# A change to a kernel

A Trainium2 kernel in Tile for eight cores. Each change is traced through the code before it is run; then its result is given, and at the end why.

## The inputs

From the reference program:

~~~python
kernel_name = 'mk_xattn_seq_d1_seqx_r4_d6b856'
~~~

The reference program's inputs, by name, type and shape, before any split over the cores:

~~~text
x: bfloat16 [16, 256, 320]
ctx_2048: bfloat16 [16, 256, 512]
fside_Bx4x4_0: bfloat16 [16, 4, 4]
L0_xattn_w_q: bfloat16 [320, 320]
L0_xattn_w_k: bfloat16 [512, 320]
L0_xattn_w_v: bfloat16 [512, 320]
L0_xattn_w_k_ip: bfloat16 [512, 320]
L0_xattn_w_v_ip: bfloat16 [512, 320]
L0_xattn_w_out: bfloat16 [320, 320]
L0_xattn_b_out: bfloat16 [320]
~~~

## The kernel

This version passes the check below.

~~~python
import numpy as np
from concourse import bass, mybir
from concourse.libnrt import PhysicalAddress, get_fabric, logical_to_physical_core_id
BF = mybir.dt.bfloat16
F32 = mybir.dt.float32
ALU = mybir.AluOpType
ACT = mybir.ActivationFunctionType
ET = mybir.EngineType
CH = [(0, 128), (128, 96), (224, 96)]
PAIR = [(0, 0), (0, 1), (0, 2), (0, 3), (1, 0), (1, 1), (1, 2), (2, 0), (2, 1), (2, 2)]
SHIFT = 16.0
LIMIT = 2.0**105
LOADS = """
tb ctx0a x0 ctx0b wq wk tf wki wv bo wvi x1 ctx1 wo
""".split()
ORDER = """
w2560 T00 X0 eT00:ACT T01 eX0 eT01 w159 Q00 K00a MC eQ00:ACT Q02 eK00a Q01 eQ02 S0 MA eQ01:ACT K00b MO E0 K01
eK00b V01 eK01 V00 eV01:ACT V02 eV00:ACT MP eV02 S1 S2 ME E1 X1 T10 eX1 K02 E2 M1_1_2:Pool eT10 Q10 eK02 Q11
S3 eQ10 M2_0_2:Pool eQ11:ACT M2_2_3 S6 E3 Q12 T11 eQ12 V10 E6 M3_0_2 eT11 S5 P100 E5 K10 M6_0_3 R10 S4 eK10
eV10:ACT S7 M5_1_2:Pool E4 V12 A10 M5_0_1 D10 K11 eV12 E7 S8 M4_0_3:Pool eK11 K12 E8 S9 eK12 P000 M7_0_2:Pool
P010 R00 E9 M8_0_3 S10 P011 A00 V11 E10 R01 M9_0_2 S11 A01 P110 eV11 E11 P111 M10_0_3:Pool D01 S12 D00 R11 OT0
A11 E12 P200 S13 eO0 P201 D11 M11_0_2:Pool OM0 R20 E13 A20 OT1 M12_0_3 S14 P210 eO1 eo0:ACT M13_0_2 E14 P211
OM1 D20 R21 A21 S15 P300 eo1:ACT D21 M14_0_3 P301 E15 OT2 P310 R30 OM3x eO2 P311 A30 OM2 M15_0_2 R31 P320 P321
A31 eo2:ACT R32 OT31 OT30 A32 eO30 OT32 eO31 OM30 eO32 OM31 OM32 eo30:ACT eo31
"""
def input_shard_spec():
    ax = ("core_a", "core_b", "hbm")
    return {"x": (ax, None, None), "ctx_2048": (ax, None, None), "fside_Bx4x4_0": (ax, None, None)}
def tables():
    import ml_dtypes
    r = np.arange(128)
    tb = np.zeros((128, 130), np.float32)
    tb[:, 0:128] = np.eye(128)
    tb[:, 128] = r >= 120
    sel = np.zeros((8, 2, 128), np.float32)
    for b in range(2):
        for m in range(4):
            sel[b * 4 + m, b, 120:124] = 1.0
            sel[b * 4 + m, b, 124 + m] = 1.0
    tf = np.zeros((128, 24), np.float32)
    tf[:, 0:16] = np.linspace(0.0, 1.0, 16, dtype=np.float32)
    tf[120:124, 16], tf[124:128, 16] = -1.0, 1.0
    tf[0:120, 17], tf[120:124, 17], tf[124:128, 17] = -1.0, -0.5, 0.5
    tf[:, 18] = r >= 120
    tf[:, 19] = (r // 16) % 2 == 0
    tf[:, 20] = (r // 16) % 2 == 1
    bf = ml_dtypes.bfloat16
    return tb.astype(bf), sel.reshape(8, 256).astype(bf), tf
def bc(ap, axis, n):
    v = ap.unsqueeze(axis)
    shape = list(v.shape)
    shape[axis] = n
    return v.broadcast_to(shape)
def phys(logical):
    return PhysicalAddress.from_phys(logical_to_physical_core_id(logical, 0, trn_type="TRN2"))
def kernel(tc, ins, outs):
    nc = tc.nc
    x, ctx, bbox = ins["x"], ins["ctx_2048"], ins["fside_Bx4x4_0"]
    wq, wk, wv = ins["L0_xattn_w_q"], ins["L0_xattn_w_k"], ins["L0_xattn_w_v"]
    wki, wvi, wo, bo = ins["L0_xattn_w_k_ip"], ins["L0_xattn_w_v_ip"], ins["L0_xattn_w_out"], ins["L0_xattn_b_out"]
    out = outs[0]
    tb_np, sel_np, tf_np = tables()
    tb_d = nc.inline_tensor(tb_np, name="ctb")
    sel_d = nc.inline_tensor(sel_np, name="csel")
    tf_d = nc.inline_tensor(tf_np, name="ctf")
    everyone = {ET.PE, ET.Activation, ET.DVE, ET.Pool, ET.SP}
    with (
        tc.sbuf_pool(name="cst", bufs=1) as cp,
        tc.sbuf_pool(name="wrk", bufs=2) as wp,
        tc.psum_pool(name="ps", bufs=1) as sp,
        tc.psum_pool(name="pm", bufs=3) as mp,
    ):
        recv = cp.tile([128, 4, 8, 320], BF, name="recv")
        flags = cp.tile([128, 8, 8], BF, name="flags")
        every = cp.tile([128, 8, 1280], BF, name="every")
        with tc.collective(replica_groups=[list(range(8))], shared_outs=[recv[:], flags[:], every[:]], sems=6) as cc:
            with tc.manual_schedule(engines=everyone):
                st = compute(tc, nc, cp, wp, sp, mp, x, ctx, bbox, wq, wk, wv, wki, wvi, wo, bo, tb_d, sel_d, tf_d)
            gather(tc, nc, cc, recv, st["ot"], out)
            bad = any_out_of_range(nc, cc, cp, mp, st["good"], st["ones"], flags)
            with tc.If(bad != 0):
                recompute(tc, nc, cc, cp, wp, sp, mp, st, every, out)
def gather(tc, nc, cc, recv, ots, out):
    fabric = get_fabric()
    for arm in tc.SwitchCoreId([ET.Pool, ET.SP], n=128):
        rank = arm.logical % 8
        root = phys(arm.logical - rank)
        if rank == 0:
            total = 0
            for r in range(1, 8):
                pa = phys(arm.logical + r)
                total += bin(fabric.get_dma_mask(pa.rid, int(pa.se_id), arm.pa.rid, int(arm.pa.se_id))).count("1")
            cc.wait_entry_barrier(synchronizes=[recv[:]])
            for u in range(4):
                b, qt = divmod(u, 2)
                dst = out.rearrange("(r b) (t p) d -> b t p r d", b=2, p=128)[b, qt]
                nc.sync.dma_start(out=dst[:, 0, :], in_=ots[u][:])
                cc.wait_inc(cc.sems[u], total, acquire=[recv[:, u]])
                nc.sync.dma_start(out=dst[:, 1:8, :], in_=recv[:, u, 1:8, :])
        else:
            mask = fabric.get_dma_mask(arm.pa.rid, int(arm.pa.se_id), root.rid, int(root.se_id))
            for u in range(4):
                cc.remote_dma(
                    recv[:, u, rank, :],
                    ots[u][:],
                    remote_sem=cc.sems[u],
                    pid=root.pnc,
                    routing_id=root.rid,
                    dma_engine_mask=mask,
                )
def in_range(nc, cp, R):
    t1 = cp.tile([128, 160], F32, name="in_lo")
    t2 = cp.tile([128, 160], F32, name="in_both")
    one = cp.tile([128, 1], BF, name="in_row")
    mine = cp.tile([128, 8], BF, name="flag")
    r = R[:].rearrange("p u s h -> p (u s h)")
    nc.vector.tensor_scalar(out=t1[:], in0=r, scalar1=1.0 / LIMIT, scalar2=None, op0=ALU.is_ge)
    nc.vector.scalar_tensor_tensor(out=t2[:], in0=r, scalar=LIMIT, in1=t1[:], op0=ALU.is_le, op1=ALU.mult)
    nc.vector.tensor_reduce(out=one[:], in_=t2[:], op=ALU.min, axis=mybir.AxisListType.X)
    nc.vector.tensor_copy(out=mine[:], in_=one[:].broadcast_to([128, 8]))
    return mine
def any_out_of_range(nc, cc, cp, mp, mine, ones, every):
    red = cp.tile([128, 1], BF, name="flag_all")
    flag = cp.tile([1, 1], mybir.dt.int32, name="bad")
    cc.remote_dma_broadcast_einops(every[:], mine[:], remote_sem=cc.sems[4], repeat="R p f -> S p R f")
    cc.wait_inc(cc.sems[4], 16, acquire=[every[:]])
    nc.vector.tensor_reduce(
        out=red[:], in_=every[:].rearrange("p r f -> p (r f)"), op=ALU.min, axis=mybir.AxisListType.X
    )
    ps = mp.tile([1, 1], F32, name="good", tag="m")
    nc.tensor.matmul(ps[:], lhsT=red[:], rhs=ones[:], start=True, stop=True)
    nc.vector.tensor_scalar(out=flag[:], in0=ps[:], scalar1=127.5, scalar2=None, op0=ALU.is_lt)
    return nc.values_load(flag[0:1, 0:1], min_val=0, max_val=1)
def recompute(tc, nc, cc, cp, wp, sp, mp, st, every, out):
    X = mybir.AxisListType.X
    K, Q, V0, V1, M01, ident, x_s, wo_s = [st[k] for k in ("K", "Q", "V0", "V1", "M01", "ident", "x_s", "wo_s")]
    K2 = cp.tile([128, 3, 4, 512], BF, name="K2")
    Q2 = cp.tile([128, 3, 512], BF, name="Q2")
    V2 = cp.tile([128, 4, 3, 320], BF, name="V2")
    M2 = cp.tile([128, 512], BF, name="M2")
    x2 = cp.tile([128, 4, 320], F32, name="x2")
    o2 = cp.tile([128, 4, 320], BF, name="o2")
    nc.gpsimd.tensor_copy(out=M2[96:128], in_=M01[96:128].rearrange("p b q -> p (b q)"))
    for b in range(2):
        us = slice(2 * b, 2 * b + 2)
        for c, (_, rows) in enumerate(CH):
            nc.gpsimd.tensor_copy(
                out=K2[0:rows, c, us], in_=bc(K[c][b][0:rows].rearrange("p a k -> p (a k)"), 1, 2)
            )
            nc.gpsimd.tensor_copy(out=Q2[0:rows, c, 256 * b : 256 * b + 256], in_=Q[c][b][0:rows])
        for k, v in enumerate((V0[b][:, :, 0:16], V1[b][:, :, 0:16], V1[b][:, :, 17:33])):
            nc.gpsimd.tensor_copy(
                out=V2[:, us, k].rearrange("p u (h d) -> p u h d", d=16), in_=bc(v, 1, 2)
            )
        nc.gpsimd.tensor_copy(out=x2[:, us], in_=x_s[b][:, :, 0:320])
    with tc.For_i(0, 4, 1) as u:
        Ku = wp.tile([128, 3, 512], BF, name="Ku")
        Qu = wp.tile([128, 3, 128], BF, name="Qu")
        Vu = wp.tile([128, 3, 320], BF, name="Vu")
        Mu = wp.tile([128, 128], BF, name="Mu")
        for rows, c in ((128, slice(0, 1)), (96, slice(1, 3))):
            nc.gpsimd.tensor_copy(
                out=Ku[0:rows, c], in_=K2[0:rows, c, bass.ds(u, 1)].rearrange("p c o k -> p (c o) k")
            )
            nc.gpsimd.tensor_copy(out=Qu[0:rows, c], in_=Q2[0:rows, c, bass.ds(u * 128, 128)])
        nc.gpsimd.tensor_copy(out=Vu[:], in_=V2[:, bass.ds(u, 1)].rearrange("p o j f -> p (o j) f"))
        nc.gpsimd.tensor_copy(out=Mu[96:128], in_=M2[96:128, bass.ds(u * 128, 128)])
        pm = mp.tile([128, 32], BF, name="pm2", tag="m")
        nc.tensor.transpose(pm[:], Mu[96:128], ident[96:128, 96:128])
        neg = wp.tile([128, 8], F32, name="neg")
        nc.vector.tensor_scalar(
            out=neg[:], in0=pm[:, 24:32], scalar1=1.0, scalar2=10000.0, op0=ALU.subtract, op1=ALU.mult
        )
        po = sp.tile([128, 2, 512], F32, name="po2", tag="s2")
        for g in range(0, 20, 4):
            ps = sp.tile([128, 3, 512], F32, name="ps2", tag="s3")
            psv = ps[:, 0:2].rearrange("p a (j k) -> p (a j) k", j=2)
            for h in range(g, g + 4):
                c, p = PAIR[h // 2]
                r = slice(32 * p, 32 * p + 32)
                nc.tensor.matmul(psv[:, h - g], lhsT=Qu[r, c], rhs=Ku[r, c, 256 * (h % 2) : 256 * (h % 2) + 256], start=True, stop=True)
            s = wp.tile([128, 4, 256], F32, name="s_")
            nc.vector.tensor_scalar(out=s[:], in0=psv, scalar1=0.25, scalar2=None, op0=ALU.mult)
            ip = s[:, :, 248:256]
            nc.vector.tensor_tensor(out=ip, in0=ip, in1=bc(neg[:], 1, 4), op=ALU.add)
            mx = wp.tile([128, 2, 4], F32, name="mx")
            sm = wp.tile([128, 2, 4], F32, name="sm")
            pb = wp.tile([128, 4, 256], BF, name="pb")
            segs = (slice(0, 248), slice(248, 256))
            for k, seg in enumerate(segs):
                v = s[:, :, seg]
                n = seg.stop - seg.start
                nc.vector.tensor_reduce(out=mx[:, k], in_=v, op=ALU.max, axis=X)
                nc.vector.tensor_tensor(out=v, in0=v, in1=bc(mx[:, k], 2, n), op=ALU.subtract)
            nc.scalar.activation(out=s[:], in_=s[:], func=ACT.Exp)
            for k, seg in enumerate(segs):
                nc.vector.tensor_reduce(out=sm[:, k], in_=s[:, :, seg], op=ALU.add, axis=X)
            nc.vector.reciprocal(out=sm[:], in_=sm[:])
            for k, seg in enumerate(segs):
                n = seg.stop - seg.start
                nc.vector.tensor_tensor(out=pb[:, :, seg], in0=s[:, :, seg], in1=bc(sm[:, k], 2, n), op=ALU.mult)
            pt = mp.tile([128, 4, 2, 128], BF, name="pt2", tag="m")
            pT = wp.tile([128, 4, 2, 128], BF, name="pT")
            for j in range(4):
                for k in range(2):
                    nc.tensor.transpose(pt[:, j, k], pb[:, j, k * 128 : k * 128 + 128], ident)
            nc.vector.tensor_copy(out=pT[:], in_=pt[:])
            for h in range(g, g + 4):
                f = slice(16 * h, 16 * h + 16)
                for k in range(3):
                    nc.tensor.matmul(
                        po[:, 0, f], lhsT=pT[:, h - g, min(k, 1)], rhs=Vu[:, k, f], start=k == 0, stop=k == 2
                    )
        a = wp.tile([128, 320], BF, name="slow_at")
        nc.vector.tensor_copy(out=a[:], in_=po[:, 0, 0:320])
        pt = mp.tile([128, 3, 128], BF, name="ptt2", tag="m")
        aT = wp.tile([128, 3, 128], BF, name="slow_aT")
        pf = mp.tile([128, 320], F32, name="pf2", tag="m")
        nc.gpsimd.memset(aT[96:97, 2, :], 1.0)
        for c, (f0, rows) in enumerate(CH):
            nc.tensor.transpose(pt[0:rows, c, :], a[:, f0 : f0 + rows], ident)
            nc.vector.tensor_copy(out=aT[0:rows, c], in_=pt[0:rows, c])
        for c, rows in enumerate((128, 96, 97)):
            nc.tensor.matmul(pf[:], lhsT=aT[0:rows, c], rhs=wo_s[0:rows, c], start=c == 0, stop=c == 2)
        nc.vector.tensor_tensor(
            out=o2[:, bass.ds(u, 1)], in0=bc(pf[:], 1, 1), in1=x2[:, bass.ds(u, 1)], op=ALU.add
        )
    cc.remote_dma_broadcast_einops(
        every[:], o2[:].rearrange("p u d -> p (u d)"), remote_sem=cc.sems[5], repeat="R p f -> S p R f"
    )
    cc.wait_inc(cc.sems[5], 16, acquire=[every[:]])
    for u in range(4):
        b, qt = divmod(u, 2)
        dst = out.rearrange("(r b) (t p) d -> b t p r d", b=2, p=128)[b, qt]
        nc.sync.dma_start(out=dst, in_=every[:].rearrange("p r (u d) -> p u r d", u=4)[:, u])
def compute(tc, nc, cp, wp, sp, mp, x, ctx, bbox, wq, wk, wv, wki, wvi, wo, bo, tb_d, sel_d, tf_d):
    tb = cp.tile([128, 130], BF, name="tb")
    sel = cp.tile([128, 2, 128], BF, name="sel")
    tf = cp.tile([128, 24], F32, name="tf")
    bb = cp.tile([8, 4], BF, name="bb")
    ctx_s = [cp.tile([128, 2, 512], BF, name=f"ctx{b}") for b in range(2)]
    x_s = [cp.tile([128, 2, 384], BF, name=f"x{b}") for b in range(2)]
    wk_s, wv_s, wvi_s = [cp.tile([128, 4, 320], BF, name=n) for n in ("wk_s", "wv_s", "wvi_s")]
    wki_s = cp.tile([128, 4, 352], BF, name="wki_s")
    wq_s = cp.tile([128, 3, 320], BF, name="wq_s")
    wo_s = cp.tile([128, 3, 320], BF, name="wo_s")
    zero = cp.tile([128, 512], BF, name="zero")
    junk = cp.tile([128, 1], F32, name="junk")
    ones = cp.tile([128, 1], BF, name="ones")
    cT = [cp.tile([128, 4, 256], BF, name=f"cT{b}") for b in range(2)]
    xT = [cp.tile([128, 3, 256], BF, name=f"xT{b}") for b in range(2)]
    K = [[cp.tile([128, 2, 256], BF, name=f"K{c}{b}") for b in range(2)] for c in range(3)]
    Q = [[cp.tile([128, 256], BF, name=f"Q{c}{b}") for b in range(2)] for c in range(3)]
    V0 = [cp.tile([128, 20, 17], BF, name=f"V0{b}") for b in range(2)]
    V1 = [cp.tile([128, 20, 34], BF, name=f"V1{b}") for b in range(2)]
    M01 = cp.tile([128, 2, 256], BF, name="M01")
    ot = [cp.tile([128, 320], BF, name=f"ot{u}") for u in range(4)]
    R = cp.tile([128, 4, 2, 20], F32, name="R")
    aT = [cp.tile([128, 3, 128], BF, name=f"aT{u}") for u in range(4)]
    ident = tb[:, 0:128]
    def w512(w):
        return w[:, :].rearrange("(c p) d -> p c d", p=128)
    ge = cp.tile([8, 2, 16], F32, name="ge")
    le = cp.tile([8, 2, 16], F32, name="le")
    inside = cp.tile([128, 16, 16], BF, name="inside")
    def full(t):
        return lambda e, w: e.dma_start(out=t, in_=w512(w))
    nc.vector.memset(sel[:], 0.0)
    for name in LOADS:
        if name == "tb":
            nc.scalar.dma_start(out=tb[:], in_=tb_d[:, :])
            nc.scalar.dma_start(out=wq_s[0:64, 2, :], in_=wq[256:320, :])
        elif name in ("ctx0a", "ctx0b"):
            t = name == "ctx0b"
            nc.sync.dma_start(out=ctx_s[0][:, int(t), :], in_=ctx[0, 128 * t : 128 * t + 128, :])
        elif name == "ctx1":
            nc.sync.dma_start(out=ctx_s[1][:], in_=ctx[1].rearrange("(t p) c -> p t c", p=128))
        elif name in ("x0", "x1"):
            b = int(name[1])
            nc.sync.dma_start(out=x_s[b][:, :, 0:320], in_=x[b].rearrange("(t p) c -> p t c", p=128))
        elif name == "wq":
            nc.sync.dma_start(out=wq_s[:, 0:2, :], in_=wq[0:256, :].rearrange("(c p) d -> p c d", p=128))
        elif name == "wo":
            nc.sync.dma_start(out=wo_s[:, 0, :], in_=wo[0:128, :])
            nc.sync.dma_start(out=wo_s[0:96, 1:3, :], in_=wo[128:320, :].rearrange("(c p) d -> p c d", p=96))
        elif name == "bo":
            nc.sync.dma_start(out=wo_s[96:97, 2, :], in_=bo[:].unsqueeze(0))
        elif name == "tf":
            nc.gpsimd.dma_start(out=tf[:], in_=tf_d[:, :])
            nc.gpsimd.dma_start(out=bb[:], in_=bbox[:, :, :].rearrange("b m c -> (b m) c"))
            nc.gpsimd.dma_start(out=sel[0:8].rearrange("k b r -> k (b r)"), in_=sel_d[:, :])
        else:
            t, w = {"wk": (wk_s, wk), "wki": (wki_s, wki), "wv": (wv_s, wv), "wvi": (wvi_s, wvi)}[name]
            nc.sync.dma_start(out=t[:, :, 0:320], in_=w512(w))
    nc.vector.memset(zero[:], 0.0)
    nc.vector.memset(ones[:], 1.0)
    nc.vector.memset(junk[:], 0.0)
    for u in range(4):
        nc.vector.memset(aT[u][96:97, 2, :], 1.0)
    nc.scalar.activation(out=junk[:], in_=junk[:], func=ACT.Exp, bias=-SHIFT, scale=0.25)
    nc.vector.memset(wq_s[64:128, 2, :], 0.0)
    for b in range(2):
        nc.vector.memset(x_s[b][:, :, 320:384], 0.0)
    nc.vector.memset(inside[:], 0.0)
    nc.vector.memset(wki_s[:, :, 320:352], 0.0)
    for b in range(2):
        nc.gpsimd.memset(V0[b][:, :, 16], 1.0)
        nc.gpsimd.memset(V1[b][:], 0.0)
        nc.gpsimd.memset(V1[b][0:120, :, 16], 1.0)
        nc.gpsimd.tensor_copy(out=V1[b][96:128, :, 33], in_=tb[96:128, 128:129].broadcast_to([32, 20]))
    live = {}
    steps = {}
    def step(name):
        def put(f):
            steps[name] = f
            return f
        return put
    def misc(name, shape, dt=F32):
        live[name] = mp.tile(shape, dt, name=name[:2], tag="m")
        return live[name]
    def copy(eng, o, i):
        if eng == "ACT":
            nc.scalar.activation(out=o, in_=i, func=ACT.Copy)
        else:
            nc.vector.tensor_copy(out=o, in_=i)
    first = (
        [(0, "k", 0), (1, "k", 0), (2, "k", 0)],
        [(3, "k", 0), (0, "k", 1)],
        [(1, "k", 1), (2, "k", 1), (3, "k", 1)],
        [(4, "q", 0), (5, "q", 0)],
        [(6, "q", 0), (7, "q", 0), (8, "q", 0)],
        [(9, "q", 0), (4, "q", 1)],
        [(5, "q", 1), (6, "q", 1), (7, "q", 1)],
        [(8, "q", 1), (9, "q", 1)],
    )
    second = [[(p, "q", qt) for p in ps] for qt in range(2) for ps in ((0, 1, 2), (3, 4), (5, 6, 7), (8, 9))]
    groups = [(0, banks) for banks in first] + [(1, banks) for banks in second]
    PT = {}
    where = {}
    PARTS = {u: [(0, 8), (8, 20)] for u in range(3)}
    PARTS[3] = [(0, 8), (8, 14), (14, 20)]
    PAIRS = {u: [[(0, 1, 2, 3)], [(4, 5, 6, 7), (8, 9)]] for u in range(2)}
    PAIRS[2] = [[(0, 1, 2), (3,)], [(4, 5, 6, 7), (8, 9)]]
    PAIRS[3] = [[(0, 1, 2), (3,)], [(4,), (5, 6)], [(7,), (8, 9)]]
    at = [wp.tile([128, 320], BF, name=f"at{u}", bufs=1) for u in range(4)]
    def tok_T(b, t):
        @step(f"T{b}{t}")
        def _(eng):
            p = misc(f"T{b}{t}", [128, 4, 128], BF)
            for i in range(4):
                nc.tensor.transpose(p[:, i, :], ctx_s[b][:, t, i * 128 : (i + 1) * 128], ident)
        @step(f"eT{b}{t}")
        def _(eng):
            copy(eng, cT[b][:, :, t * 128 : t * 128 + 128], live.pop(f"T{b}{t}")[:])
    def x_T(b):
        @step(f"X{b}")
        def _(eng):
            p = misc(f"X{b}", [128, 3, 256], BF)
            for i in range(3):
                for t in range(2):
                    nc.tensor.transpose(
                        p[:, i, t * 128 : t * 128 + 128], x_s[b][:, t, i * 128 : i * 128 + 128], ident
                    )
        @step(f"eX{b}")
        def _(eng):
            copy(eng, xT[b][:], live.pop(f"X{b}")[:])
    def k_proj(name, b, c, lo, hi):
        f0, rows = CH[c]
        @step(name)
        def _(eng):
            pk = misc(name, [128, 256])
            for i in range(4):
                m = min(hi, 248)
                nc.tensor.matmul(
                    pk[0:rows, lo:m], lhsT=wk_s[:, i, f0 : f0 + rows], rhs=cT[b][:, i, lo:m], start=i == 0, stop=i == 3
                )
            if hi > 248:
                for i in range(4):
                    nc.tensor.matmul(
                        pk[:, 248:256], lhsT=wki_s[:, i, f0 : f0 + 128], rhs=cT[b][:, i, 248:256], start=i == 0, stop=i == 3
                    )
        @step("e" + name)
        def _(eng):
            nc.vector.tensor_tensor(
                out=K[c][b][0:rows, :, lo:hi],
                in0=bc(live.pop(name)[0:rows, lo:hi], 1, 2),
                in1=bc(tf[0:rows, 19:21], 2, hi - lo),
                op=ALU.mult,
            )
    def q_proj(b, c):
        f0, rows = CH[c]
        @step(f"Q{b}{c}")
        def _(eng):
            pq = misc(f"Q{b}{c}", [128, 256])
            for i in range(3):
                nc.tensor.matmul(
                    pq[0:rows, :], lhsT=wq_s[:, i, f0 : f0 + rows], rhs=xT[b][:, i, :], start=i == 0, stop=i == 2
                )
        @step(f"eQ{b}{c}")
        def _(eng):
            copy(eng, Q[c][b][0:rows, :], live.pop(f"Q{b}{c}")[0:rows, :])
    def v_proj(b, j):
        @step(f"V{b}{j}")
        def _(eng):
            pv = misc(f"V{b}{j}", [128, 320])
            t = min(j, 1)
            for i in range(4):
                nc.tensor.matmul(
                    pv[:],
                    lhsT=cT[b][:, i, t * 128 : t * 128 + 128],
                    rhs=(wvi_s if j == 2 else wv_s)[:, i, :],
                    start=i == 0,
                    stop=i == 3,
                )
        @step(f"eV{b}{j}")
        def _(eng):
            pv = live.pop(f"V{b}{j}")[:].rearrange("p (h d) -> p h d", d=16)
            if j == 0:
                copy(eng, V0[b][:, :, 0:16], pv)
            elif j == 1:
                copy(eng, V1[b][0:120, :, 0:16], pv[0:120])
            else:
                nc.vector.tensor_scalar(
                    out=V1[b][96:128, :, 17:33], in0=pv[96:128], scalar1=tf[96:128, 18:19], scalar2=None, op0=ALU.mult
                )
    @step("MC")
    def _(eng):
        g = bc(tf[0:8, 0:16], 1, 2)
        nc.vector.tensor_tensor(out=ge[:], in0=g, in1=bc(bb[:, 0:2], 2, 16), op=ALU.is_ge)
        nc.vector.tensor_tensor(out=le[:], in0=g, in1=bc(bb[:, 2:4], 2, 16), op=ALU.is_le)
    @step("MA")
    def _(eng):
        nc.vector.tensor_tensor(out=ge[:], in0=ge[:], in1=le[:], op=ALU.mult)
    @step("MO")
    def _(eng):
        nc.vector.tensor_tensor(out=inside[0:8], in0=bc(ge[:, 0], 1, 16), in1=bc(ge[:, 1], 2, 16), op=ALU.mult)
    @step("MP")
    def _(eng):
        pm = misc("MP", [128, 2, 256])
        for b in range(2):
            nc.tensor.matmul(
                pm[:, b, :], lhsT=sel[:, b, :], rhs=inside[:].rearrange("k y x -> k (y x)"), start=True, stop=True
            )
    @step("ME")
    def _(eng):
        nc.vector.tensor_scalar(
            out=M01[96:128],
            in0=live.pop("MP")[96:128],
            scalar1=tf[96:128, 16:17],
            scalar2=tf[96:128, 17:18],
            op0=ALU.mult,
            op1=ALU.is_ge,
        )
    def attention(g):
        b, banks = groups[g]
        n = len(banks)
        @step(f"S{g}")
        def _(eng):
            ps = sp.tile([128, n, 512], F32, name=f"ps{n}", tag=f"s{n}")
            live[f"S{g}"] = ps
            for z in range(4):
                for i, (pr, kind, j) in enumerate(banks):
                    c, p = PAIR[pr]
                    r = slice(32 * p, 32 * p + 32)
                    if kind == "k":
                        if z > 1:
                            continue
                        kt, par, q0, w = j, z, 0, 256
                    else:
                        kt, par, q0, w = z // 2, z % 2, j * 128, 128
                    nc.tensor.matmul(
                        ps[:, i, z * w : z * w + w],
                        lhsT=K[c][b][r, par, kt * 128 : kt * 128 + 128],
                        rhs=Q[c][b][r, q0 : q0 + w],
                        start=True,
                        stop=True,
                    )
        @step(f"E{g}")
        def _(eng):
            pt = cp.tile([128, n, 512], BF, name=f"PT{g}")
            PT[g] = pt
            nc.scalar.activation(
                out=pt[:].rearrange("p a q -> p (a q)"),
                in_=live.pop(f"S{g}")[:].rearrange("p a q -> p (a q)"),
                func=ACT.Exp,
                bias=-SHIFT,
                scale=0.25,
            )
            for i, (pr, kind, j) in enumerate(banks):
                for par in range(2):
                    for z in range(2):
                        if kind == "k":
                            where[b, 2 * pr + par, j, z] = (pt, i, par * 256 + z * 128)
                        else:
                            where[b, 2 * pr + par, z, j] = (pt, i, z * 256 + par * 128)
        def mask(lo, hi):
            @step(f"M{g}_{lo}_{hi}")
            def _(eng):
                kind, j = banks[lo][1:]
                if kind == "k":
                    v = PT[g][96:128, lo:hi].rearrange("p i (a q) -> p (i a) q", a=2)
                    m = bc(M01[96:128, b, :], 1, 2 * (hi - lo))
                else:
                    v = PT[g][96:128, lo:hi, 256:512].rearrange("p i (a q) -> p i a q", a=2)
                    m = bc(bc(M01[96:128, b, j * 128 : j * 128 + 128], 1, 2), 1, hi - lo)
                (nc.gpsimd if eng == "Pool" else nc.vector).tensor_tensor(out=v, in0=v, in1=m, op=ALU.mult)
        for lo in range(n):
            for hi in range(lo + 1, n + 1):
                mask(lo, hi)
    def unit(u):
        b, qt = divmod(u, 2)
        parts = []
        def part(k):
            h0, h1 = PARTS[u][k]
            n = h1 - h0
            def pv(z):
                @step(f"P{u}{k}{z}")
                def _(eng):
                    t = misc(f"P{u}{k}", [128, 12, 34]) if z == 0 else live[f"P{u}{k}"]
                    for h in [2 * pr + par for pr in PAIRS[u][k][z] for par in range(2)]:
                        for kt in (1, 0):
                            pt, i, off = where[b, h, kt, qt]
                            nc.tensor.matmul(
                                t[:, h - h0, 0 : 34 if kt else 17],
                                lhsT=pt[:, i, off : off + 128],
                                rhs=(V1 if kt else V0)[b][:, h, :],
                                start=kt == 1,
                                stop=kt == 0,
                            )
            for z in range(len(PAIRS[u][k])):
                pv(z)
            a = wp.tile([128, 2, n, 16], BF, name=f"a{u}{k}", bufs=1)
            def view():
                return live[f"P{u}{k}"][:, 0:n, :].rearrange("p h (s d) -> p s h d", s=2)
            r = R[:, u, :, h0:h1]
            @step(f"R{u}{k}")
            def _(eng):
                nc.vector.reciprocal(out=r, in_=view()[:, :, :, 16])
            @step(f"A{u}{k}")
            def _(eng):
                nc.vector.tensor_tensor(out=a[:], in0=view()[:, :, :, 0:16], in1=bc(r, 3, 16), op=ALU.mult)
                live.pop(f"P{u}{k}")
            if u == 3:
                parts.append(a)
                return
            @step(f"D{u}{k}")
            def _(eng):
                nc.vector.tensor_tensor(
                    out=at[u][:, 16 * h0 : 16 * h1].rearrange("p (h d) -> p h d", d=16),
                    in0=a[:, 0],
                    in1=a[:, 1],
                    op=ALU.add,
                )
        for k in range(len(PARTS[u])):
            part(k)
        def start(psum):
            nc.tensor.matmul(psum, lhsT=ident, rhs=x_s[b][:, qt, 0:320], start=True, stop=False)
        def oproj(psum, c):
            rows = 97 if c == 2 else CH[c][1]
            nc.tensor.matmul(psum, lhsT=aT[u][0:rows, c], rhs=wo_s[0:rows, c], start=False, stop=c == 2)
        if u < 3:
            @step(f"OT{u}")
            def _(eng):
                pt = misc(f"OT{u}", [128, 3, 128], BF)
                for c, (f0, rows) in enumerate(CH):
                    nc.tensor.transpose(pt[0:rows, c, :], at[u][:, f0 : f0 + rows], ident)
            @step(f"eO{u}")
            def _(eng):
                pt = live.pop(f"OT{u}")
                copy(eng, aT[u][:, 0], pt[:, 0])
                copy(eng, aT[u][0:96, 1:3], pt[0:96, 1:3])
            @step(f"OM{u}")
            def _(eng):
                po = misc(f"OM{u}", [128, 320])
                start(po[:])
                for c in range(3):
                    oproj(po[:], c)
            @step(f"eo{u}")
            def _(eng):
                copy(eng, ot[u][:], live.pop(f"OM{u}")[:])
            return
        def back(c):
            rows = CH[c][1]
            @step(f"OT3{c}")
            def _(eng):
                pt = misc(f"OT3{c}", [128, 128])
                for k in range(2):
                    nc.tensor.matmul(
                        pt[0:rows],
                        lhsT=parts[c][:, k].rearrange("p h d -> p (h d)"),
                        rhs=ident,
                        start=k == 0,
                        stop=k == 1,
                    )
            @step(f"eO3{c}")
            def _(eng):
                copy(eng, aT[3][0:rows, c], live.pop(f"OT3{c}")[0:rows])
            @step(f"OM3{c}")
            def _(eng):
                oproj(live["OM3"], c)
        for c in range(3):
            back(c)
        @step("OM3x")
        def _(eng):
            live["OM3"] = sp.tile([128, 3, 512], F32, name="end", tag="s3")[:, 0, 0:320]
            start(live["OM3"])
        for k in range(2):
            @step(f"eo3{k}")
            def _(eng, k=k):
                f = slice(0, 176) if k == 0 else slice(176, 320)
                copy("DVE" if k else "ACT", ot[3][:, f], live["OM3"][:, f])
    for b in range(2):
        for t in range(2):
            tok_T(b, t)
        x_T(b)
        for c in range(3):
            if b or c:
                k_proj(f"K{b}{c}", b, c, 0, 256)
            q_proj(b, c)
            v_proj(b, c)
    k_proj("K00a", 0, 0, 0, 128)
    k_proj("K00b", 0, 0, 128, 256)
    for g in range(16):
        attention(g)
    for u in range(4):
        unit(u)
    pw = sp.tile([128, 3, 512], F32, name="warm", tag="s3")
    def warm(cols):
        while cols > 0:
            n = min(cols, 512)
            nc.tensor.matmul(pw[:, 0, 0:n], lhsT=zero[:, 0:128], rhs=zero[:, 0:n], start=True, stop=True)
            cols -= n
    for name in ORDER.split():
        if name[0] == "w":
            warm(int(name[1:]))
        else:
            name, _, eng = name.partition(":")
            steps[name](eng)
    good = in_range(nc, cp, R)
    return dict(ot=ot, good=good, ones=ones, K=K, Q=Q, V0=V0, V1=V1, M01=M01, ident=ident, x_s=x_s, wo_s=wo_s)
~~~

## The check

Each version is built for the chip and then run in the instruction-level simulator with its race detector on. The run must end, and the outputs must be finite and agree with the reference within bounds. A version can fail by a data race, a semaphore race, a deadlock, NaN or inf, wrong values, a read of memory that it has not written, or a refusal by the build. The simulator fills memory that was never written with NaN and refuses most reads of bytes that still belong to an earlier tile. Tile gives a tile its slot at its first write; tiles of one tag take their slots in the order in which the code first writes them, while other ready work may be reordered; a deadlock over slots is found when the kernel is built. The race detector takes semaphore waits and drains, with what follows from them, as order. Queue order serves between TensorE's matmuls and transposes, except in the row-tile case below; on another engine it does not order a compute instruction's write after an earlier compute instruction's read, whatever the distance. It also counts as data races, when nothing orders them, two engines on one PSUM bank and 32-partition quadrant, reads included; two matmuls from different row tiles of one tiling mode into one bank and quadrant; and two Pool instructions in which different Q7 cores both read or both write the same 16 partitions, the cores being counted from each operand's start partition. A wait on an engine's compute instruction covers its earlier compute instructions. Most reads of SBUF or PSUM bytes last written under another tensor's name are refused, padding included.

## Change 1, to the kernel above

~~~diff
--- before.py
+++ after.py
@@ -9,19 +9,21 @@
 CH = [(0, 128), (128, 96), (224, 96)]
 PAIR = [(0, 0), (0, 1), (0, 2), (0, 3), (1, 0), (1, 1), (1, 2), (2, 0), (2, 1), (2, 2)]
 SHIFT = 16.0
+IP0 = (120, 112)
+PE_ADDS_X = (2, 3)
 LIMIT = 2.0**105
 LOADS = """
-tb ctx0a x0 ctx0b wq wk tf wki wv bo wvi x1 ctx1 wo
+tb ctx0a x0 ctx0b wk tf wq wki wv bo wvi ctx1 wo x1
 """.split()
 ORDER = """
-w2560 T00 X0 eT00:ACT T01 eX0 eT01 w159 Q00 K00a MC eQ00:ACT Q02 eK00a Q01 eQ02 S0 MA eQ01:ACT K00b MO E0 K01
-eK00b V01 eK01 V00 eV01:ACT V02 eV00:ACT MP eV02 S1 S2 ME E1 X1 T10 eX1 K02 E2 M1_1_2:Pool eT10 Q10 eK02 Q11
-S3 eQ10 M2_0_2:Pool eQ11:ACT M2_2_3 S6 E3 Q12 T11 eQ12 V10 E6 M3_0_2 eT11 S5 P100 E5 K10 M6_0_3 R10 S4 eK10
-eV10:ACT S7 M5_1_2:Pool E4 V12 A10 M5_0_1 D10 K11 eV12 E7 S8 M4_0_3:Pool eK11 K12 E8 S9 eK12 P000 M7_0_2:Pool
-P010 R00 E9 M8_0_3 S10 P011 A00 V11 E10 R01 M9_0_2 S11 A01 P110 eV11 E11 P111 M10_0_3:Pool D01 S12 D00 R11 OT0
-A11 E12 P200 S13 eO0 P201 D11 M11_0_2:Pool OM0 R20 E13 A20 OT1 M12_0_3 S14 P210 eO1 eo0:ACT M13_0_2 E14 P211
-OM1 D20 R21 A21 S15 P300 eo1:ACT D21 M14_0_3 P301 E15 OT2 P310 R30 OM3x eO2 P311 A30 OM2 M15_0_2 R31 P320 P321
-A31 eo2:ACT R32 OT31 OT30 A32 eO30 OT32 eO31 OM30 eO32 OM31 OM32 eo30:ACT eo31
+w2560 T00 X0 eT00 T01 eX0 eT01:ACT K01a MC K02a eK01a Q01 eK02a Q02 eQ01:ACT MA Q00 MO cI0 eQ02:ACT K02b eQ00
+S3 eK02b S2 E3 K00a V00 xb0 eK00a V01 E2 eV00 xb1 K00b eV01 K01b eK00b S1 eK01b S4 E1 T11 MP eT11 X1 E4 ME S5
+cI1 VI eX1 T10 E5 eV02 M4_2_3:Pool S6 Q10 eT10 eV12 E6 V10 M4_0_2:Pool M5_0_2 Q11 eV10 S7 eQ10:ACT M6_0_2 S0
+eQ11:ACT K12 E7 M6_2_3:Pool Q12 eK12 E0 K10 eQ12 M7_0_2:Pool K11 eK10 S15 eK11 S8 E15 P000 P010 R00 E8 P011
+A00 M15_0_2:Pool S9 R01 P100 D00 A01 P110 R10 E9 D01 M8_0_3:Pool P111 A10 S10 R11 OT0 D10 E10 A11 V11 eO0 S11
+M9_0_2:Pool D11 eV11 OM0 E11 M10_0_3 P200 eo0 S12 P201 M11_0_2 E12 OT1 P210 R20 eO1 P211 A20 S13 R21 OM1 D20
+E13 A21 S14 M12_0_3 E14 D21 P300 M13_0_2 OT2 eo1 P301 eO2 P310 R30 OM2 M14_0_3 A30 P311 eo2:ACT OM3x P320 R31
+P321 OT30 A31 R32 eO30:ACT OT31 A32 eO31:ACT OM30 OT32 OM31 eO32 OM32 eo3:ACT
 """
 def input_shard_spec():
     ax = ("core_a", "core_b", "hbm")
@@ -29,21 +31,25 @@
 def tables():
     import ml_dtypes
     r = np.arange(128)
-    tb = np.zeros((128, 130), np.float32)
+    tb = np.zeros((128, 132), np.float32)
     tb[:, 0:128] = np.eye(128)
-    tb[:, 128] = r >= 120
     sel = np.zeros((8, 2, 128), np.float32)
+    tf = np.zeros((128, 26), np.float32)
+    tf[:, 0:16] = np.linspace(0.0, 1.0, 16, dtype=np.float32)
+    tf[:, 24] = (r // 16) % 2 == 0
+    tf[:, 25] = (r // 16) % 2 == 1
     for b in range(2):
+        i0 = IP0[b]
+        ip = (r >= i0) & (r < i0 + 8)
+        tb[:, 128 + b], tb[:, 130 + b] = ip, ~ip
+        sel[b * 4 : b * 4 + 4, b, i0 : i0 + 4] = 1.0
         for m in range(4):
-            sel[b * 4 + m, b, 120:124] = 1.0
-            sel[b * 4 + m, b, 124 + m] = 1.0
-    tf = np.zeros((128, 24), np.float32)
-    tf[:, 0:16] = np.linspace(0.0, 1.0, 16, dtype=np.float32)
-    tf[120:124, 16], tf[124:128, 16] = -1.0, 1.0
-    tf[0:120, 17], tf[120:124, 17], tf[124:128, 17] = -1.0, -0.5, 0.5
-    tf[:, 18] = r >= 120
-    tf[:, 19] = (r // 16) % 2 == 0
-    tf[:, 20] = (r // 16) % 2 == 1
+            sel[b * 4 + m, b, i0 + 4 + m] = 1.0
+        scale, least, is_ip, is_text = tf[:, 16 + 4 * b : 20 + 4 * b].T
+        least[:] = -1.0
+        scale[i0 : i0 + 4], least[i0 : i0 + 4] = -1.0, -0.5
+        scale[i0 + 4 : i0 + 8], least[i0 + 4 : i0 + 8] = 1.0, 0.5
+        is_ip[:], is_text[:] = ip, ~ip
     bf = ml_dtypes.bfloat16
     return tb.astype(bf), sel.reshape(8, 256).astype(bf), tf
 def bc(ap, axis, n):
@@ -140,18 +146,25 @@
     M2 = cp.tile([128, 512], BF, name="M2")
     x2 = cp.tile([128, 4, 320], F32, name="x2")
     o2 = cp.tile([128, 4, 320], BF, name="o2")
-    nc.gpsimd.tensor_copy(out=M2[96:128], in_=M01[96:128].rearrange("p b q -> p (b q)"))
+    V1s = cp.tile([128, 20, 34], BF, name="V1s")
+    swap = ((0, 0, 112), (120, 112, 8), (112, 120, 8))
+    for src, dst, n in swap:
+        nc.sync.dma_start(out=V1s[dst : dst + n], in_=V1[1][src : src + n])
+    nc.gpsimd.tensor_copy(out=M2[96:128, 0:256], in_=M01[96:128, 0])
+    nc.gpsimd.tensor_copy(out=M2[96:128, 256:512], in_=M01[96:128, 1])
+    nc.sync.dma_start(out=M2[120:128, 256:512], in_=M01[112:120, 1])
     for b in range(2):
         us = slice(2 * b, 2 * b + 2)
         for c, (_, rows) in enumerate(CH):
-            nc.gpsimd.tensor_copy(
-                out=K2[0:rows, c, us], in_=bc(K[c][b][0:rows].rearrange("p a k -> p (a k)"), 1, 2)
-            )
+            k2 = K2[0:rows, c, us].rearrange("p u (a k) -> p u a k", a=2)
+            for src, dst, n in ((0, 0, 256),) if b == 0 else ((0, 0, 240), (248, 240, 8), (240, 248, 8)):
+                nc.gpsimd.tensor_copy(
+                    out=k2[:, :, :, dst : dst + n], in_=bc(K[c][b][0:rows, :, src : src + n], 1, 2)
+                )
             nc.gpsimd.tensor_copy(out=Q2[0:rows, c, 256 * b : 256 * b + 256], in_=Q[c][b][0:rows])
-        for k, v in enumerate((V0[b][:, :, 0:16], V1[b][:, :, 0:16], V1[b][:, :, 17:33])):
-            nc.gpsimd.tensor_copy(
-                out=V2[:, us, k].rearrange("p u (h d) -> p u h d", d=16), in_=bc(v, 1, 2)
-            )
+        v1 = V1s if b else V1[0]
+        for k, v in enumerate((V0[b][:, :, 0:16], v1[:, :, 0:16], v1[:, :, 17:33])):
+            nc.gpsimd.tensor_copy(out=V2[:, us, k].rearrange("p u (h d) -> p u h d", d=16), in_=bc(v, 1, 2))
         nc.gpsimd.tensor_copy(out=x2[:, us], in_=x_s[b][:, :, 0:320])
     with tc.For_i(0, 4, 1) as u:
         Ku = wp.tile([128, 3, 512], BF, name="Ku")
@@ -234,9 +247,9 @@
         dst = out.rearrange("(r b) (t p) d -> b t p r d", b=2, p=128)[b, qt]
         nc.sync.dma_start(out=dst, in_=every[:].rearrange("p r (u d) -> p u r d", u=4)[:, u])
 def compute(tc, nc, cp, wp, sp, mp, x, ctx, bbox, wq, wk, wv, wki, wvi, wo, bo, tb_d, sel_d, tf_d):
-    tb = cp.tile([128, 130], BF, name="tb")
+    tb = cp.tile([128, 132], BF, name="tb")
     sel = cp.tile([128, 2, 128], BF, name="sel")
-    tf = cp.tile([128, 24], F32, name="tf")
+    tf = cp.tile([128, 26], F32, name="tf")
     bb = cp.tile([8, 4], BF, name="bb")
     ctx_s = [cp.tile([128, 2, 512], BF, name=f"ctx{b}") for b in range(2)]
     x_s = [cp.tile([128, 2, 384], BF, name=f"x{b}") for b in range(2)]
@@ -244,6 +257,9 @@
     wki_s = cp.tile([128, 4, 352], BF, name="wki_s")
     wq_s = cp.tile([128, 3, 320], BF, name="wq_s")
     wo_s = cp.tile([128, 3, 320], BF, name="wo_s")
+    bo_s = cp.tile([128, 320], BF, name="bo_s")
+    xb = [cp.tile([128, 320], F32, name=f"xb{u}") for u in range(4)]
+    cI = cp.tile([128, 4, 128], BF, name="cI")
     zero = cp.tile([128, 512], BF, name="zero")
     junk = cp.tile([128, 1], F32, name="junk")
     ones = cp.tile([128, 1], BF, name="ones")
@@ -274,7 +290,10 @@
             t = name == "ctx0b"
             nc.sync.dma_start(out=ctx_s[0][:, int(t), :], in_=ctx[0, 128 * t : 128 * t + 128, :])
         elif name == "ctx1":
-            nc.sync.dma_start(out=ctx_s[1][:], in_=ctx[1].rearrange("(t p) c -> p t c", p=128))
+            nc.sync.dma_start(out=ctx_s[1][:, 0, :], in_=ctx[1, 0:128, :])
+            nc.sync.dma_start(out=ctx_s[1][0:112, 1, :], in_=ctx[1, 128:240, :])
+            nc.scalar.dma_start(out=ctx_s[1][112:120, 1, :], in_=ctx[1, 248:256, :])
+            nc.scalar.dma_start(out=ctx_s[1][120:128, 1, :], in_=ctx[1, 240:248, :])
         elif name in ("x0", "x1"):
             b = int(name[1])
             nc.sync.dma_start(out=x_s[b][:, :, 0:320], in_=x[b].rearrange("(t p) c -> p t c", p=128))
@@ -285,6 +304,7 @@
             nc.sync.dma_start(out=wo_s[0:96, 1:3, :], in_=wo[128:320, :].rearrange("(c p) d -> p c d", p=96))
         elif name == "bo":
             nc.sync.dma_start(out=wo_s[96:97, 2, :], in_=bo[:].unsqueeze(0))
+            nc.sync.dma_start(out=bo_s[:], in_=bo[:].partition_broadcast(128))
         elif name == "tf":
             nc.gpsimd.dma_start(out=tf[:], in_=tf_d[:, :])
             nc.gpsimd.dma_start(out=bb[:], in_=bbox[:, :, :].rearrange("b m c -> (b m) c"))
@@ -306,8 +326,9 @@
     for b in range(2):
         nc.gpsimd.memset(V0[b][:, :, 16], 1.0)
         nc.gpsimd.memset(V1[b][:], 0.0)
-        nc.gpsimd.memset(V1[b][0:120, :, 16], 1.0)
-        nc.gpsimd.tensor_copy(out=V1[b][96:128, :, 33], in_=tb[96:128, 128:129].broadcast_to([32, 20]))
+        nc.gpsimd.tensor_copy(out=V1[b][:, :, 16], in_=tb[:, 130 + b : 131 + b].broadcast_to([128, 20]))
+        nc.gpsimd.tensor_copy(out=V1[b][:, :, 33], in_=tb[:, 128 + b : 129 + b].broadcast_to([128, 20]))
+    nc.gpsimd.memset(cI[:], 0.0)
     live = {}
     steps = {}
     def step(name):
@@ -323,18 +344,12 @@
             nc.scalar.activation(out=o, in_=i, func=ACT.Copy)
         else:
             nc.vector.tensor_copy(out=o, in_=i)
-    first = (
-        [(0, "k", 0), (1, "k", 0), (2, "k", 0)],
-        [(3, "k", 0), (0, "k", 1)],
-        [(1, "k", 1), (2, "k", 1), (3, "k", 1)],
-        [(4, "q", 0), (5, "q", 0)],
-        [(6, "q", 0), (7, "q", 0), (8, "q", 0)],
-        [(9, "q", 0), (4, "q", 1)],
-        [(5, "q", 1), (6, "q", 1), (7, "q", 1)],
-        [(8, "q", 1), (9, "q", 1)],
-    )
-    second = [[(p, "q", qt) for p in ps] for qt in range(2) for ps in ((0, 1, 2), (3, 4), (5, 6, 7), (8, 9))]
-    groups = [(0, banks) for banks in first] + [(1, banks) for banks in second]
+    groups = [
+        (b, [(p, "qk"[b == 0], j) for p in ps])
+        for b in range(2)
+        for j in range(2)
+        for ps in ((0, 1, 2), (3, 4), (5, 6, 7), (8, 9))
+    ]
     PT = {}
     where = {}
     PARTS = {u: [(0, 8), (8, 20)] for u in range(3)}
@@ -369,22 +384,27 @@
         @step(name)
         def _(eng):
             pk = misc(name, [128, 256])
+            ip = 128 + IP0[b]
+            m = min(hi, 248) if b == 0 else hi
             for i in range(4):
-                m = min(hi, 248)
                 nc.tensor.matmul(
                     pk[0:rows, lo:m], lhsT=wk_s[:, i, f0 : f0 + rows], rhs=cT[b][:, i, lo:m], start=i == 0, stop=i == 3
                 )
-            if hi > 248:
+            if hi == 256:
                 for i in range(4):
                     nc.tensor.matmul(
-                        pk[:, 248:256], lhsT=wki_s[:, i, f0 : f0 + 128], rhs=cT[b][:, i, 248:256], start=i == 0, stop=i == 3
+                        pk[:, ip : ip + 8],
+                        lhsT=wki_s[:, i, f0 : f0 + 128],
+                        rhs=cT[b][:, i, ip : ip + 8],
+                        start=i == 0,
+                        stop=i == 3,
                     )
         @step("e" + name)
         def _(eng):
             nc.vector.tensor_tensor(
                 out=K[c][b][0:rows, :, lo:hi],
                 in0=bc(live.pop(name)[0:rows, lo:hi], 1, 2),
-                in1=bc(tf[0:rows, 19:21], 2, hi - lo),
+                in1=bc(tf[0:rows, 24:26], 2, hi - lo),
                 op=ALU.mult,
             )
     def q_proj(b, c):
@@ -403,26 +423,44 @@
         @step(f"V{b}{j}")
         def _(eng):
             pv = misc(f"V{b}{j}", [128, 320])
-            t = min(j, 1)
             for i in range(4):
                 nc.tensor.matmul(
-                    pv[:],
-                    lhsT=cT[b][:, i, t * 128 : t * 128 + 128],
-                    rhs=(wvi_s if j == 2 else wv_s)[:, i, :],
-                    start=i == 0,
-                    stop=i == 3,
+                    pv[:], lhsT=cT[b][:, i, j * 128 : j * 128 + 128], rhs=wv_s[:, i, :], start=i == 0, stop=i == 3
                 )
         @step(f"eV{b}{j}")
         def _(eng):
             pv = live.pop(f"V{b}{j}")[:].rearrange("p (h d) -> p h d", d=16)
+            text = tf[:, 19 + 4 * b : 20 + 4 * b]
             if j == 0:
                 copy(eng, V0[b][:, :, 0:16], pv)
-            elif j == 1:
+            elif b == 0:
                 copy(eng, V1[b][0:120, :, 0:16], pv[0:120])
+            elif eng == "ACT":
+                nc.scalar.activation(out=V1[b][:, :, 0:16], in_=pv, func=ACT.Copy, scale=text)
             else:
-                nc.vector.tensor_scalar(
-                    out=V1[b][96:128, :, 17:33], in0=pv[96:128], scalar1=tf[96:128, 18:19], scalar2=None, op0=ALU.mult
-                )
+                nc.vector.tensor_scalar(out=V1[b][:, :, 0:16], in0=pv, scalar1=text, scalar2=None, op0=ALU.mult)
+    def ip_tokens(b):
+        @step(f"cI{b}")
+        def _(eng):
+            i0 = IP0[b]
+            (nc.gpsimd if eng == "Pool" else nc.vector).tensor_copy(
+                out=cI[:, :, i0 : i0 + 8], in_=cT[b][:, :, 128 + i0 : 136 + i0]
+            )
+        @step(f"eV{b}2")
+        def _(eng):
+            pv = (live.pop if b else live.get)("VI")[96:128].rearrange("p (h d) -> p h d", d=16)
+            nc.vector.tensor_scalar(
+                out=V1[b][96:128, :, 17:33],
+                in0=pv,
+                scalar1=tf[96:128, 18 + 4 * b : 19 + 4 * b],
+                scalar2=None,
+                op0=ALU.mult,
+            )
+    @step("VI")
+    def _(eng):
+        pv = misc("VI", [128, 320])
+        for i in range(4):
+            nc.tensor.matmul(pv[:], lhsT=cI[:, i, :], rhs=wvi_s[:, i, :], start=i == 0, stop=i == 3)
     @step("MC")
     def _(eng):
         g = bc(tf[0:8, 0:16], 1, 2)
@@ -443,14 +481,16 @@
             )
     @step("ME")
     def _(eng):
-        nc.vector.tensor_scalar(
-            out=M01[96:128],
-            in0=live.pop("MP")[96:128],
-            scalar1=tf[96:128, 16:17],
-            scalar2=tf[96:128, 17:18],
-            op0=ALU.mult,
-            op1=ALU.is_ge,
-        )
+        pm = live.pop("MP")
+        for b in range(2):
+            nc.vector.tensor_scalar(
+                out=M01[96:128, b],
+                in0=pm[96:128, b],
+                scalar1=tf[96:128, 16 + 4 * b : 17 + 4 * b],
+                scalar2=tf[96:128, 17 + 4 * b : 18 + 4 * b],
+                op0=ALU.mult,
+                op1=ALU.is_ge,
+            )
     def attention(g):
         b, banks = groups[g]
         n = len(banks)
@@ -556,8 +596,9 @@
         def start(psum):
             nc.tensor.matmul(psum, lhsT=ident, rhs=x_s[b][:, qt, 0:320], start=True, stop=False)
         def oproj(psum, c):
-            rows = 97 if c == 2 else CH[c][1]
-            nc.tensor.matmul(psum, lhsT=aT[u][0:rows, c], rhs=wo_s[0:rows, c], start=False, stop=c == 2)
+            pe = u in PE_ADDS_X
+            rows = 97 if pe and c == 2 else CH[c][1]
+            nc.tensor.matmul(psum, lhsT=aT[u][0:rows, c], rhs=wo_s[0:rows, c], start=c == 0 and not pe, stop=c == 2)
         if u < 3:
             @step(f"OT{u}")
             def _(eng):
@@ -572,12 +613,20 @@
             @step(f"OM{u}")
             def _(eng):
                 po = misc(f"OM{u}", [128, 320])
-                start(po[:])
+                if u in PE_ADDS_X:
+                    start(po[:])
                 for c in range(3):
                     oproj(po[:], c)
+            @step(f"xb{u}")
+            def _(eng):
+                nc.gpsimd.tensor_tensor(out=xb[u][:], in0=x_s[b][:, qt, 0:320], in1=bo_s[:], op=ALU.add)
             @step(f"eo{u}")
             def _(eng):
-                copy(eng, ot[u][:], live.pop(f"OM{u}")[:])
+                po = live.pop(f"OM{u}")[:]
+                if u in PE_ADDS_X:
+                    copy(eng, ot[u][:], po)
+                else:
+                    nc.vector.tensor_tensor(out=ot[u][:], in0=po, in1=xb[u][:], op=ALU.add)
             return
         def back(c):
             rows = CH[c][1]
@@ -604,22 +653,23 @@
         def _(eng):
             live["OM3"] = sp.tile([128, 3, 512], F32, name="end", tag="s3")[:, 0, 0:320]
             start(live["OM3"])
-        for k in range(2):
-            @step(f"eo3{k}")
-            def _(eng, k=k):
-                f = slice(0, 176) if k == 0 else slice(176, 320)
-                copy("DVE" if k else "ACT", ot[3][:, f], live["OM3"][:, f])
+        @step("eo3")
+        def _(eng):
+            copy("ACT", ot[3][:], live["OM3"])
     for b in range(2):
         for t in range(2):
             tok_T(b, t)
         x_T(b)
+        ip_tokens(b)
         for c in range(3):
-            if b or c:
+            if b:
                 k_proj(f"K{b}{c}", b, c, 0, 256)
+            else:
+                k_proj(f"K{b}{c}a", b, c, 0, 128)
+                k_proj(f"K{b}{c}b", b, c, 128, 256)
             q_proj(b, c)
-            v_proj(b, c)
-    k_proj("K00a", 0, 0, 0, 128)
-    k_proj("K00b", 0, 0, 128, 256)
+            if c < 2:
+                v_proj(b, c)
     for g in range(16):
         attention(g)
     for u in range(4):
~~~

### Trace

1. Hunks in order.
 - Constants: `IP0`, `PE_ADDS_X`; new `LOADS` and `ORDER`.
 - `tables`: `tb` 132 wide, `tf` 26 wide, columns per batch.
 - `recompute`: `V1s`, DMA swaps of V1 and M2, Pool copies that swap K columns.
 - `compute`: `bo_s`, `xb`, `cI`; ctx1 in four DMAs; bias broadcast; V1 ones columns.
 - `groups` regrouped; `k_proj` ip columns at `128 + IP0[b]`; one `VI` product for both batches; `ME` per batch.
 - `oproj`/`eo`: units 0 and 1 add x and bias outside the PE; `eo3` in one piece.

2. Is batch 1's token permutation consistent? Tile 1 of ctx1 gets tokens 248..255 on rows 112..119 and tokens 240..247 on rows 120..127, so the ip tokens sit at columns 240..247 of `cT[1]`. `ip = 128 + 112 = 240`, `cI[:, :, 112:120]` reads `cT[1][:, :, 240:248]`, and `tf`/`tb`/`sel` use rows 112..119. Batch 0 keeps rows 120..127 and columns 248..255. All agree. `scale, least, is_ip, is_text` are row views of the transposed slice, so the assignments land in `tf`. A non-ip row has scale 0 and least -1, giving mask 1.

3. K for batch 1: the text group writes columns 0..255 to `stop`, then the ip group starts on 240..247. The Trainium skill's PSUM page says that `first_mm` clears written-bits of the bank, not data. The text group is complete, so the other columns keep their sums, and the ip columns are overwritten and then accumulated. For batch 0, `K0cb` writes 128..247 and 248..255; `K0ca` reads back only 0..127. No unwritten column is read.

4. `VI`: the memset of `cI` (Pool) precedes `cI0` and `cI1` (DVE). `ORDER` has `cI0` after `eT01:ACT`, and `cI1` after `eT11`, before `VI`. `eV02` uses `live.get` and `eV12` uses `live.pop`, in that order. Rows 112..119 carry batch 1 and rows 120..127 batch 0; the is_ip column masks the rest of 96..127. V1 rows outside keep the Pool memset zero. Values hold.

5. Scores. `"qk"[b == 0]` gives "k" for batch 0, "q" for batch 1. First trips: S3 (pairs 8, 9) needs K[2] columns 0..127 and Q[2], after `eK02a`, `eQ02`. S2 needs K[1], K[2], Q[1], Q[2]: ready. Middle: S4 needs K00b; `eK00b` precedes it. S15 follows `eK12` and `eQ12`; S8 follows `eK10`; S9 follows `eK11`. Last: S14 is ready. Each bank holds one pair, hence one row tile.

6. Tags s3 and s2, one buffer each. s3: warm, S2, S4, S6, S0, S8, S10, S12, S14, end; E2, E4, E6, E0, E8, E10, E12, E14 each come before the next writer. s2: S3, S1, S5, S7, S15, S9, S11, S13, each after the preceding E. No wait points forward in the listing.

7. Tag m, three buffers. At Q10, live tiles are VI, T10, Q10; `eV12` frees VI before V10. At Q11: Q10, V10, Q11. At P210: P20, OT1, P21. At OT2: OM1, P30, OT2.
 At OM2: P30, P31, OM2, because `A30` stands after OM2. OT2's slot was freed by `eO2`. Even if P30's slot were required, `A30` on DVE needs P301 and R30, both listed before OM2, and stands behind `M14_0_3`, whose E14 is listed before OM2 too, so no cycle arises. At OT30: P31, P32, OT30. The count never exceeds three.

8. Masks: batch 0 needs groups 4..7 only (kt 1); batch 1 needs 8..15. M4 (two pieces), M5, M6 (two pieces), M7, M15, M8..M14 are all listed. P000 follows M4 and M5; P011 follows M7; P201 follows M9; P211 follows M11; P301 follows M13; P311 follows M14; P321 follows M15. `where` offsets match the z loops of S. `eV10`, `eV11`, `eV12` precede P200.

9. Output. For u = 0, 1, `oproj` has `start=c == 0`, and c = 2 uses 96 rows, so bias is not added twice. `xb[u]` is written by Pool from `x_s[0]` and `bo_s` before `eo`, which has one PSUM and one SBUF input: legal. u = 2, 3 keep `start` and row 96. `OM3x` precedes `OM30`; `eo3` follows `OM32`. `bo[:].partition_broadcast(128)` is a repeated DMA source; the skill's DMA page allows a source to repeat.

10. Do Q7 cores collide? V1 memset and both V1 copies start at partition 0. The masks and the `M01` copies start at 96, always the same cores. `xb` starts at 0. The M2 DMA after Pool writes is a tracked overlap. Operands that start at 0 and operands that start at 96 put different cores on partitions 96..127, so those pairs need an order between them, which Tile likely supplies.

11. Recompute: K columns 240..247 take source 248, and 248..255 take source 240. `V1s` rows are all written by three DMAs: 0..111, 112..119, 120..127. `M2[120:128, 256:512]` takes M01 rows 112..119. Natural order is restored.

12. SBUF bytes per partition, padded to 32.
 - recv, flags, every: 41088.
 - PT: 40 banks × 1024 = 40960.
 - Other `compute` constants, with all four `xb`: 58944.
 - Range check: 1408.
 - Recompute constants with `V1s` 1376: 33120.
 - wp single: `at` 2560 + `a` 5120 = 7680.
 - wp double: 15712 × 2 = 31424.
 
 Total 214624, against about 208 KiB, taken here as 212992. That is 1632 over if every declared tile counts.

13. Correction of step 12: `xb[2]`, `xb[3]` and `at[3]` are never written, since ORDER has only `xb0` and `xb1`. A tile receives its slot at its first write, so 2560 + 640 drop out: 211424, which fits by 1568. The earlier kernel declared `at3` unwritten as well. The Trainium skill gives the limit only as about 208 KiB, so this is narrow.

14. Weighing: every new operand has a writer listed earlier, slots never run out in issue order, and the permuted tokens agree on both paths. The riskiest access is the SBUF total, closed by the first-write rule with only `xb0`/`xb1` in ORDER; a refusal for space remains the main alternative. The forecast is that the version passes.

Verdict before the run: it passes the check (chance of passing: 69 in 100).

### Result

The version was refused by the build.

~~~text
ValueError: Not enough space for pool "wrk" with 38.1875 kb per partition, max_allocated=0 in MemoryType.SB. There was 36.4375 kb per partition left
Pool allocated at kernel.py:101
~~~

## Trying a fix

Step 12 found it. Its two wp sums, with unwritten `at[3]`, make the demanded 39104 bytes (38.1875 KiB); 37312 (36.4375) remain, 1792 short. So step 13's exclusion fails. Dropping unused `xb[2]` and `xb[3]` supplies 2560 where the change added them.

~~~diff
--- before.py
+++ after.py
@@ -259,5 +259,5 @@
     wo_s = cp.tile([128, 3, 320], BF, name="wo_s")
     bo_s = cp.tile([128, 320], BF, name="bo_s")
-    xb = [cp.tile([128, 320], F32, name=f"xb{u}") for u in range(4)]
+    xb = [cp.tile([128, 320], F32, name=f"xb{u}") for u in range(2)]
     cI = cp.tile([128, 4, 128], BF, name="cI")
     zero = cp.tile([128, 512], BF, name="zero")
~~~

Two tiles of 1280 bytes leave pool "cst", so 39872 bytes remain for a demand of 39104, 768 to spare. Only `xb0` and `xb1` are in ORDER, and `eo2` takes the copy branch, so no index reaches past the list. The main risk is a race or wrong value that the refusal hid; slots, masks and token permutation hold on a recount. Chance of passing: 84 in 100.

The patched version passed the check.

The pass confirms that `xb[2]` and `xb[3]` were counted: dropping them freed at least the 1792 bytes missing. The spare of 768 is arithmetic that no run printed, and the patched version was not run on a chip. The patch cures the fault and gives up nothing, since `ORDER` never runs `xb2` or `xb3`. Making all four `xb` tiles BF would free as much but round the sum of x and bias.

## Why change 1 failed

The build reserves a pool's room for its declared tiles, written or not. The message shows it for "wrk", and the passing run shows it for "cst".

Before the change "cst" was smaller by 8192 bytes: `xb` 5120, `V1s` 1376, `cI` 1024, `bo_s` 640 and 32 for the wider `tf`. With the same "wrk" tiles, that left about 6400 bytes spare (derived, not printed by a run).

On a chip. The build refuses this version, so no program exists and nothing reaches a chip.

The trace in hindsight. Step 12 reached a total 1632 bytes over the 212992 it took as the limit. Step 13 then threw it away: "`xb[2]`, `xb[3]` and `at[3]` are never written ... so 2560 + 640 drop out". It took the rule about when a tile gets its slot as a rule about how much space a pool reserves, without checking.

For `at[3]` the message disproves this, since the request includes its 640 bytes. For `xb[2]` and `xb[3]` the patched version disproves it: had they taken no room, removing their declarations could not have made the pool fit.

Step 13's remark that the earlier kernel also declared `at3` unwritten proves nothing, because that kernel had room to spare. Step 14 rested the pass on the same rule.

The printed "cst" tiles leave 160 bytes more than the message reports, which no printed line explains. The Trainium skill's SBUF page gives the 208 KiB only as approximate, so a margin as small as step 13's 1568 bytes needs more care than the word "narrow".

To carry over. When a change adds constant tiles to a nearly full SBUF, sum the declared tiles of each pool (tiles of one tag count once, at the largest, times its buffers), including list entries that no scheduled step writes; a slot given at first write does not shrink the pool's reservation.
